# A change to a kernel

A Trainium2 kernel in raw Bass. Each change is traced through the code before it is run; then its result is given, and at the end why.

## The inputs

From the reference program:

~~~python
kernel_name = 'mk_xattn_seq_d4_seqx_r8_bc9e06'
~~~

The reference program's inputs, by name, type and shape:

~~~text
x: float32 [32, 64, 256]
ctx_2048: float32 [32, 64, 256]
mask_1x1xSxS2_fc1: float32 [1, 1, 64, 64]
mask_Bx1xSxS2_ff1: float32 [32, 1, 64, 64]
L0_xattn_w_qk: float32 [64, 64]
L0_xattn_w_v: float32 [64, 64]
L0_xattn_b_v: float32 [64]
L0_xattn_w_t: float32 [64, 64]
L0_xattn_b_t: float32 [64]
L1_xattn_ln1_s: float32 [256]
L1_xattn_ln1_b: float32 [256]
L1_xattn_w_qkv: float32 [256, 768]
L1_xattn_b_qkv: float32 [768]
L1_xattn_w_ao: float32 [256, 256]
L1_xattn_b_ao: float32 [256]
L1_xattn_ln2_s: float32 [256]
L1_xattn_ln2_b: float32 [256]
L1_xattn_w_q: float32 [256, 256]
L1_xattn_b_q: float32 [256]
L1_xattn_w_kv: float32 [256, 512]
L1_xattn_b_kv: float32 [512]
L1_xattn_w_co: float32 [256, 256]
L1_xattn_b_co: float32 [256]
L1_xattn_ln3_s: float32 [256]
L1_xattn_ln3_b: float32 [256]
L1_xattn_w1: float32 [256, 1024]
L1_xattn_b1: float32 [1024]
L1_xattn_w2: float32 [1024, 256]
L1_xattn_b2: float32 [256]
L2_xattn_ln1_s: float32 [256]
L2_xattn_ln1_b: float32 [256]
L2_xattn_w_qkv: float32 [256, 768]
L2_xattn_b_qkv: float32 [768]
L2_xattn_w_ao: float32 [256, 256]
L2_xattn_b_ao: float32 [256]
L2_xattn_ln2_s: float32 [256]
L2_xattn_ln2_b: float32 [256]
L2_xattn_w_q: float32 [256, 256]
L2_xattn_b_q: float32 [256]
L2_xattn_w_kv: float32 [256, 512]
L2_xattn_b_kv: float32 [512]
L2_xattn_w_co: float32 [256, 256]
L2_xattn_b_co: float32 [256]
L2_xattn_ln3_s: float32 [256]
L2_xattn_ln3_b: float32 [256]
L2_xattn_w1: float32 [256, 1024]
L2_xattn_b1: float32 [1024]
L2_xattn_w2: float32 [1024, 256]
L2_xattn_b2: float32 [256]
L3_xattn_ln1_w: float32 [256]
L3_xattn_ln1_b: float32 [256]
L3_xattn_ln2_w: float32 [256]
L3_xattn_ln2_b: float32 [256]
L3_xattn_maa_x: float32 [256]
L3_xattn_maa_w1: float32 [256, 160]
L3_xattn_maa_w2: float32 [5, 32, 256]
L3_xattn_maa_stack: float32 [5, 256]
L3_xattn_time_decay: float32 [256]
L3_xattn_decay_w1: float32 [256, 64]
L3_xattn_decay_w2: float32 [64, 256]
L3_xattn_faaaa: float32 [32, 8]
L3_xattn_Wr: float32 [256, 256]
L3_xattn_Wk: float32 [256, 256]
L3_xattn_Wv: float32 [256, 256]
L3_xattn_Wg: float32 [256, 256]
L3_xattn_Wo: float32 [256, 256]
L3_xattn_gn_w: float32 [256]
L3_xattn_gn_b: float32 [256]
L3_xattn_ffn_maa_k: float32 [256]
L3_xattn_ffn_maa_r: float32 [256]
L3_xattn_ffn_Wk: float32 [256, 256]
L3_xattn_ffn_Wr: float32 [256, 256]
L3_xattn_ffn_Wv: float32 [256, 256]
~~~

## The kernel

This version passes the check below. Parts that the changes do not touch are left out, as marked.

~~~python
from contextlib import ExitStack
import numpy as np
import concourse.bass as bass
from concourse import mybir
F32 = mybir.dt.float32
ALU = mybir.AluOpType
ACT = mybir.ActivationFunctionType
AX = mybir.AxisListType.X
P = 128
B, S, D = 32, 64, 256
T = B * S
NP = 4
GT = NP * P
GB = GT // S
NG = T // GT
NC = D // P
NH, HD = 16, 16
NPAIR = NH // 2
PF = 2 * HD
NR = P // PF
NPP = NPAIR // 2
VW = PF + 1
DFF = 1024
NJ = DFF // P
LAYERS = 2
TURNS = LAYERS * NG
# ... lines 27 to 30 left out
SETS = {"first": 3, "middle": 3, "last": 4}
# ... lines 32 to 40 left out
WL, WL_SETS, WL_COLS = packed(first=(("qk", 2 * D), ("v", D)), middle=(("ao", D), ("k2", D), ("v2", D), ("q2", D)),
                              last=(("co", D), ("w1", DFF)))
VL, VL_SETS, VL_COLS = packed(first=(("ln1_s", 2), ("ln1_b", 2), ("bq", 4), ("bk", 2)),
                              middle=(("ln2_s", 2), ("ln2_b", 2), ("bq2", 4), ("bk2", 2)),
                              last=(("ln3_s", 2), ("ln3_b", 2), ("b1", NJ)))
RL, RL_SETS, RL_COLS = packed(first=(("bv", D),), middle=(("bao", D), ("bv2", D), ("bco", D)), last=(("b2", D),))
# ... lines 47 to 56 left out
def build(nc, io):
    ctx = ExitStack()
    with ctx:
        def sb(name, *shape):
            return ctx.enter_context(nc.sbuf_tensor(name, [P, *shape], F32))
        ps = ctx.enter_context(nc.psum_tensor("ps", [P, 8, 512], F32))
        x_mid = nc.dram_tensor("x_mid", [T, D], F32, kind="Internal").ap()
        sem = lambda n: ctx.enter_context(nc.semaphore(n))
        ld_b, ld_c = sem("ld_b"), sem("ld_c")
        ld_set = {s: sem("ld_" + s) for s in SETS}
        sizes_b = {"self_q": (NC, GB, 2, S), "self_k": (NC, GB, NR, S), "self_v": (GB, NPP, 2 * VW)}
# ... lines 68 to 70 left out
        area = sb("area", max(sum(map(size, sizes_b.values())), sum(map(size, sizes_c.values()))))
# ... lines 72 to 78 left out
        with ExitStack() as layer_ctx:
            def sb(name, *shape):
                return layer_ctx.enter_context(nc.sbuf_tensor(name, [P, *shape], F32))
            weights |= {
                "wl": sb("wl", NC, WL_COLS), "w2": sb("w2", NJ, D), "vl": sb("vl", VL_COLS), "rl": sb("rl", RL_COLS),
# ... lines 84 to 88 left out
def load_set(w, io, layer, s):
    wl, vl, rl = (slice(*spans[s]) for spans in (WL_SETS, VL_SETS, RL_SETS))
# ... lines 91 to 104 left out
def phase_a(nc, io, ps, w, x_mid, ld_b, ld_set):
    ctx = ExitStack()
    with ctx:
# ... lines 108 to 130 left out
        def _(sp):
# ... lines 132 to 140 left out
            with sp.Fori(0, NG - 1) as it:
# ... lines 142 to 149 left out
            sp.wait_ge(out_ok, NP * NG)
            sp.dma_start(o_rows[NG - 1], x_out[:, :, :]).then_inc(stored, 16)
            sp.wait_ge(stored, 16 * NG)
        @block.gpsimd
        def _(pool):
# ... lines 155 to 158 left out
            with pool.Fori(0, NG) as it:
                pool.wait_ge(out_free, it + 1)
                for p in range(NP):
                    pool.wait_ge(gate_ok, NP * it + p + 1)
                    pool.tensor_tensor(x_out[:, p, :], x_keep[:, p, :], gate[:, p % 2, :], ALU.add).then_inc(out_ok, 1)
        @block.tensor
        def _(pe):
            pe.wait_ge(ld_w, 16 * 3)
            with pe.Fori(0, NG) as it:
# ... lines 168 to 179 left out
                def energy(p):
# ... lines 181 to 183 left out
                    for j in range(2):
                        for b in range(2):
                            h = slice(b * S, (b + 1) * S)
# ... lines 187 to 222 left out
        def _(act):
            act.wait_ge(ld_w, 16 * 3)
            with act.Fori(0, NG) as it:
# ... lines 226 to 230 left out
                def exps(p):
# ... lines 232 to 234 left out
                    for i in range(4):
                        a = act.activation(att[:, p % 2, i, :], ps[:, EN + 2 * (p % 2) + i // 2, (i % 2) * D:(i % 2 + 1) * D],
                                           ACT.Exp, bias=neg_max[:, p, i:i + 1], accum_out=row_sum[:, p, i:i + 1])
                    a.then_inc(exp_ok, 1)
                def relu(p):
# ... lines 240 to 242 left out
                    act.activation(gate[:, p % 2, :], ps[:, TPS, 0:D], ACT.Relu, bias=bt[:, 0:1]).then_inc(gate_ok, 1)
# ... lines 244 to 257 left out
        def _(dve):
            dve.wait_ge(ld_w, 16 * 3)
            with dve.Fori(0, NG) as it:
# ... lines 261 to 265 left out
                def values(p):
                    dve.wait_ge(xv_ps, NP * it + p + 1)
                    dve.tensor_tensor(xv_b[:, p % 2, :].rearrange("q (j c) -> q j c", j=2),
                                      ps[:, XV, 0:D].rearrange("q (j c) -> q j c", j=2),
                                      bv[:, :].unsqueeze(1).broadcast_to([P, 2, P]), ALU.add).then_inc(xvb_ok, 1)
# ... lines 271 to 281 left out
                def difference(p):
                    dve.wait_ge(xr_ps, NP * it + p + 1)
                    dve.tensor_scalar(col_inv[:, p % 2, :], ps[:, XR, D:2 * D], 1e-7, None, ALU.add).then_inc(eps_ok, 1)
# ... lines 285 to 293 left out
                values(0)
                for p in range(NP):
                    row_max(p)
                    scale_values(p)
                    if p + 1 < NP:
                        values(p + 1)
# ... lines 300 to 302 left out
def phase_b(nc, io, ps, w, x_mid, ld_b, ld_c, ld_set):
    ctx = ExitStack()
    with ctx:
# ... lines 306 to 309 left out
        def sems(n, name):
            return [sem(f"{name}{i + 1}") for i in range(n)]
        x_in, x_cur, x_mlp, x_out = sb("x_in", NP, D), sb("x_cur", NP, D), sb("x_mlp", NP, D), sb("x_out", NP, D)
        enc = sb("enc", NC, GT)
# ... lines 314 to 317 left out
        hT = sb("hT", NC, GT)
        qM = [w["self_q"], sb("cross_q", NC, GB, 2, S)]
        kB = [w["self_k"], sb("cross_k", NC, GB, NR, S)]
        vP = [w["self_v"], sb("cross_v", GB, NPP, 2 * VW)]
        sc = sb("sc", 2, 2, NPAIR, S)
        neg_max = sb("neg_max", 2, 2 * NPAIR)
        pT = sb("pT", 2, NPP, P)
        inv_sum, c_tok = sb("inv_sum", 2, NPAIR), sb("c_tok", 2, P)
        cT = sb("cT", 2, GT)
        pre, poly = sb("pre", 4, GT), sb("poly", 4, GT)
        act_g = sb("act_g", NJ, GT)
# ... lines 329 to 335 stand in the diff
        pT_ps, pT_ok, v_sum_ps, inv_ok, tok_ok, c_ps, c_ok = (sem(n) for n in ("pT_ps", "pT_ok", "v_sum_ps", "inv_ok", "tok_ok", "c_ps", "c_ok"))
        o_ps, res_ok = sem("o_ps"), sem("res_ok")
        hid_ps, pre_ok, sq_ok, poly_ok, arg_ok, th_ok, g_ok = (sem(n) for n in ("hid_ps", "pre_ok", "sq_ok", "poly_ok", "arg_ok", "th_ok", "g_ok"))
        m_ps, out_ok = sem("m_ps"), sem("out_ok")
        rows = x_mid.rearrange("(g p q) d -> g q p d", p=NP, q=P)
        enc_cols = io["ctxT"].rearrange("(c p) (g t) -> g p c t", p=P, g=NG)
        mask_rows = io["cross_mask"].rearrange("(g b q) k -> g q b k", b=GB, q=S)
        def weight(n, c, a=0, b=None):
            lo, hi = WL[n]
            return w["wl"][:, c, lo + a:hi if b is None else lo + b]
        def vec(n, i, f=slice(0, P)):
            return w["vl"][f, VL[n][0] + i:VL[n][0] + i + 1]
        def row(n):
            return w["rl"][:, slice(*RL[n])]
        def tile(a, n, p):
            return (2 * n + a) * NP + p
        def after(engine, semaphore, count):
            if not (isinstance(count, int) and count == 0):
# ... lines 354 to 359 stand in the diff
            def one(view, group):
                return view[bass.ds(group, 1)].rearrange("g p c t -> (g p) c t")
            def load_enc(n, src):
                sp.wait_ge(v_ps[1], 2 * n)
                sp.dma_start(enc[:, :, :], src).then_inc(ld_enc, 16)
            def load_mask(n, src):
# ... lines 366 to 368 left out
            def load_x(n, src):
                sp.wait_ge(res_ok, tile(0, n, 0) - NP)
# ... lines 371 to 379 left out
            def mark_ready(s, layer):
                sp.wait_ge(ld_set[s], 16 * SETS[s] * (layer + 1))
                sp.sem_inc(ready[s], NG)
            sp.dma_start(x_in[:, :, :], rows[0]).then_inc(ld_x, 16)
            sp.dma_start(enc[:, :, :], enc_cols[0]).then_inc(ld_enc, 16)
# ... lines 385 to 389 left out
            load_x(1, rows[1])
            with sp.Fori(0, NG - 2) as it:
                load_enc(it + 1, one(enc_cols, it + 1))
                load_mask(it + 1, one(mask_rows, it + 1))
                load_x(it + 2, one(rows, it + 2))
                store(it, one(rows, it))
# ... lines 396 to 403 stand in the diff
            mark_ready("first", 1)
# ... lines 405 to 412 stand in the diff
            load_x(n + 2, rows[1])
            store(n, rows[n])
            reload("last")
            mark_ready("last", 1)
            with sp.Fori(NG, TURNS - 2) as it:
                load_enc(it + 1, one(enc_cols, it - (NG - 1)))
                load_mask(it + 1, one(mask_rows, it - (NG - 1)))
                load_x(it + 2, one(rows, it - (NG - 2)))
                store(it, one(rows, it - NG))
            n = TURNS - 2
            load_enc(n + 1, enc_cols[NG - 1])
            load_mask(n + 1, mask_rows[NG - 1])
            store(n, rows[NG - 2])
# ... lines 426 to 428 left out
            store(TURNS - 1, rows[NG - 1])
        @block.gpsimd
        def _(pool):
            pool.wait_ge(smask_ok, 2)
            pool.wait_ge(zero_ok, N_ZERO)
            def add_bias(ln, n, p):
                if ln < 2:
                    pool.wait_ge(xc_ok[ln], NP * n + p + 1 if ln == 0 else tile(0, n, p) + 1)
                    x = (x_in, x_cur)[ln]
                    pool.tensor_tensor(x[:, p, :], x[:, p, :], row(("bao", "bco")[ln]), ALU.add).then_inc(bias_ok[ln], 1)
                else:
                    pool.wait_ge(res_ok, tile(1, n, p) + 1)
                    pool.wait_ge(out_ok, NP * n + NP)
                    pool.tensor_tensor(x_mlp[:, p, :], x_cur[:, p, :], row("b2"), ALU.add).then_inc(bias_ok[ln], 1)
            def add_mask(a, n, p):
                pool.wait_ge(mul_ok, tile(a, n, p) + 1)
# ... lines 445 to 450 left out
                pool.tensor_tensor(t, t, m, ALU.add).then_inc(add_ok, 1)
# ... lines 452 to 457 left out
            def cube(n, j):
                pool.wait_ge(poly_ok, NJ * n + j + 1)
                pool.tensor_tensor(poly[:, j % 4, :], poly[:, j % 4, :], pre[:, j % 4, :], ALU.mult).then_inc(arg_ok, 1)
            def cross(n, nxt):
                add_mask(1, n, 0)
                add_mask(1, n, 1)
                pool.wait_ge(ready["last"], n + 1)
                if nxt is not None:
                    pool.wait_ge(ready["middle"], nxt + 1)
                for p in range(NP):
# ... lines 468 to 473 left out
                    if nxt is not None:
                        if p >= 2:
                            add_mask(0, nxt, p - 2)
                        add_bias(0, nxt, p)
                if nxt is None:
                    inv_std(1, n, NP - 1)
                    add_bias(2, n, NP - 1)
                    for j in range(NJ):
                        cube(n, j)
            def self_attention(n, last):
                if last is None:
                    add_mask(0, n, 0)
                    add_mask(0, n, 1)
                    pool.wait_ge(ready["middle"], n + 1)
                    for p in range(NP):
                        add_bias(0, n, p)
                cubes = ((), (0, 1), (2, 3, 4), (5, 6)) if last is not None else ((),) * NP
                for p in range(NP):
                    if p >= 1:
                        inv_std(0, n, p - 1)
                    elif last is not None:
# ... lines 495 to 497 left out
                    if p == 0 and last is not None:
# ... lines 499 to 505 left out
                if last is not None:
                    cube(last, NJ - 1)
# ... lines 508 to 516 left out
        @block.tensor
        def _(pe):
            pe.wait_ge(ld_b, 16 * N_B_CONST)
            pe.wait_ge(zero_ok, N_ZERO)
            def project_T(name, rhs, c, done, first=0, bank=YB):
                for k in range(NC):
# ... lines 523 to 534 stand in the diff
            def norm_T(ln, n):
                for p in range(NP):
                    pe.wait_ge(xc_ok[min(ln, 1)], (NP * n if ln == 0 else tile(ln - 1, n, 0)) + p + 1)
                    for c in range(NC):
                        mm = pe.transpose(ps[:, NORM_BANK[ln] + c, p * P:(p + 1) * P], xc[:, p, c * P:(c + 1) * P], w["ident"][:, :])
                mm.then_inc(ln_ps[ln], 1)
# ... lines 541 to 546 stand in the diff
                if c == 0:
                    pe.wait_ge(h_ok[0], 2 * n + 2)
                    pe.wait_ge(ready["first"], n + 1)
                project_T("qk", hT, c, q_ps[0])
            def keys_1(n, c):
# ... lines 552 to 579 stand in the diff
                        mm = pe.matmul(ps[:, SC + b, c * D:(c + 1) * D], qM[a][:, c, 2 * p + b, :, :].rearrange("f h q -> f (h q)"),
                                       kB[a][:, c, 2 * p + b, :, :].rearrange("f r k -> f (r k)"), start=True, stop=True)
                mm.then_inc(sc_ps, 1)
            def probs_T(a, n, p):
                pe.wait_ge(exp_ok, tile(a, n, p) + 1)
                for b in range(2):
# ... lines 586 to 589 left out
            def times_v(a, n, p):
                if p == 0:
                    pe.wait_ge(v_ok[a], 2 * n + 2)
                pe.wait_ge(pT_ok, 2 * tile(a, n, p) + 2)
                after(pe, c_ok, tile(a, n, p))
                after(pe, res_ok, tile(a, n, p))
# ... lines 596 to 605 left out
            def out_project(a, n, p):
                if p == 0:
                    pe.wait_ge(ready[("middle", "last")[a]], n + 1)
                pe.wait_ge(c_ok, tile(a, n, p) + 1)
                for par in range(2):
                    mm = pe.matmul(ps[:, OUT, 0:D], cT[:, par, p * P:(p + 1) * P], weight(("ao", "co")[a], par),
                                   start=(par == 0), stop=(par == 1))
# ... lines 613 to 620 stand in the diff
            def hidden(n, j):
                if j < 2:
                    pe.wait_ge(h_ok[2], 2 * n + 2)
                else:
                    pe.wait_ge(sq_ok, NJ * n + j - 1)
                for k in range(NC):
# ... lines 627 to 640 stand in the diff
            def cross(n, nxt):
                beside = nxt is not None
                if beside:
                    first_norm_T(nxt)
                scores(1, n, 0)
                if beside:
                    queries_1(nxt, 0)
                scores(1, n, 1)
# ... lines 649 to 670 stand in the diff
                    third_norm_T(n, None)
                    hidden(n, 0)
                    hidden(n, 1)
# ... lines 674 to 680 stand in the diff
                    scores(0, n, 0)
                    scores(0, n, 1)
                for p in range(NP):
                    probs_T(0, n, p)
                    if p >= 1:
                        out_project(0, n, p - 1)
                    elif beside:
                        out_project(1, last, NP - 1)
                    if beside and p == 1:
                        third_norm_T(last, n)
# ... lines 691 to 713 stand in the diff
            for c in range(2):
                queries_1(0, c)
            for c in range(2):
# ... lines 717 to 722 stand in the diff
                self_attention(it + 1, it)
            cross(TURNS - 1, None)
        @block.scalar
        def _(act):
            act.wait_ge(ld_b, 16 * N_B_CONST)
            act.wait_ge(zero_ok, N_ZERO)
            def norm_out(ln, n):
                act.wait_ge(ready[("first", "middle", "last")[ln]], n + 1)
                act.wait_ge(ln_ps[ln], n + 1)
                for c in range(NC):
                    act.activation(hT[:, c, :], ps[:, (YB, CX, YB)[ln] + c, :], ACT.Identity, bias=vec(f"ln{ln + 1}_b", c),
                                   scale=vec(f"ln{ln + 1}_s", c)).then_inc(h_ok[ln], 1)
            def queries(a, n, c):
                act.wait_ge(q_ps[a], 2 * n + c + 1)
# ... lines 737 to 749 stand in the diff
                act.activation(t, t, ACT.Exp).then_inc(exp_ok, 1)
            def copy_pT(a, n, p):
                for b in range(2):
                    act.wait_ge(pT_ps, 2 * tile(a, n, p) + b + 1)
                    act.activation(pT[:, b, :, :].rearrange("k i q -> k (i q)"), ps[:, PT + b, :], ACT.Copy).then_inc(pT_ok, 1)
            def copy_cT(a, n, p):
# ... lines 756 to 758 left out
            def pre_square(n, j):
                act.wait_ge(hid_ps, NJ * n + j + 1)
                if j >= 4:
                    act.wait_ge(g_ok, NJ * n + j - 3)
                act.activation(pre[:, j % 4, :], ps[:, YB + j % 2, :], ACT.Identity, bias=vec("b1", j)).then_inc(pre_ok, 1)
                act.activation(poly[:, j % 4, :], ps[:, YB + j % 2, :], ACT.Square, bias=vec("b1", j)).then_inc(sq_ok, 1)
            def tanh(n, j):
                act.wait_ge(arg_ok, NJ * n + j + 1)
                t = poly[:, j % 4, :]
                act.activation(t, t, ACT.Tanh, scale=GELU_C).then_inc(th_ok, 1)
            def cross(n, nxt):
                beside = nxt is not None
                if beside:
                    norm_out(0, nxt)
                    queries(0, nxt, 0)
# ... lines 774 to 788 stand in the diff
                    pre_square(n, 0)
                    for j in range(NJ):
                        if j + 1 < NJ:
                            pre_square(n, j + 1)
                        tanh(n, j)
            def self_attention(n, last):
                beside = last is not None
                if not beside:
                    exps(0, n, 0)
                for p in range(NP):
                    if p >= 1:
                        copy_cT(0, n, p - 1)
                    elif beside:
                        copy_cT(1, last, NP - 1)
# ... lines 803 to 812 stand in the diff
                            tanh(last, 0)
                        elif p == 2:
                            pre_square(last, 2)
                            tanh(last, 1)
                            pre_square(last, 3)
                            tanh(last, 2)
                            pre_square(last, 4)
                        elif p == 3:
# ... lines 821 to 826 left out
                if beside:
                    pre_square(last, 7)
                    tanh(last, 6)
                    tanh(last, 7)
                norm_out(1, n)
# ... lines 832 to 840 stand in the diff
                self_attention(it + 1, it)
            cross(TURNS - 1, None)
        @block.vector
        def _(dve):
            for a in range(2):
                dve.memset(kB[a][:, :, :, :, :], 0.0).then_inc(zero_ok, 1)
                dve.memset(vP[a][:, :, :, :], 0.0).then_inc(zero_ok, 1)
            dve.wait_ge(zero_ok, 4)
            for a in range(2):
                for odd in range(2):
                    dve.memset(vP[a][odd * S:(odd + 1) * S, :, :, odd * VW + PF:odd * VW + VW], 1.0).then_inc(zero_ok, 1)
# ... lines 852 to 856 left out
            dve.tensor_scalar(self_add[:, :], w["self_mask"][:, :], 10000.0, -10000.0, ALU.mult, ALU.add).then_inc(smask_ok, 1)
            dve.wait_ge(smask_ok, 2)
            def stats(s, count, src, tiles):
                for p in tiles:
                    dve.bn_stats(bn[:, p, :], src[:, p, :]).then_inc(bn_ok[s], 1)
                dve.wait_ge(bn_ok[s], count + tiles[-1] + 1)
# ... lines 863 to 865 left out
                for p in tiles:
                    dve.wait_ge(mv_ok[s], count + p + 1)
                    dve.tensor_scalar(var[:, p:p + 1], mv[:, p, 1:2], EPS, None, ALU.add).then_inc(var_ok[s], 1)
            def norm(s, count, src, p):
                dve.wait_ge(rstd_ok[s], count + p + 1)
                dve.tensor_scalar(xc[:, p, :], src[:, p, :], mv[:, p, 0:1], rstd[:, p:p + 1], ALU.subtract, ALU.mult).then_inc(xc_ok[s], 1)
            def first_norm(n):
                dve.wait_ge(ld_x, 16 * n + 16)
                stats(0, NP * n, x_in, range(NP))
                if not isinstance(n, int):
# ... lines 876 to 895 stand in the diff
                dve.wait_ge(ld_mask, 32 * n + 32)
                dve.tensor_scalar(cross_mul[:, :, :], raw_mask[:, :, :], HD ** -0.5, None, ALU.mult).then_inc(cmask_ok, 1)
                dve.tensor_scalar(cross_add[:, :, :], raw_mask[:, :, :], 10000.0, -10000.0, ALU.mult, ALU.add).then_inc(cmask_ok, 1)
                dve.wait_ge(cmask_ok, 2 * n + 2)
            def mask(a, n, p):
                dve.wait_ge(sc_ps, tile(a, n, p) + 1)
                if a == 0:
                    dve.tensor_tensor(sc[:, p % 2, :, :, :].rearrange("q b i k -> q (b i) k"),
                                      ps[:, SC:SC + 2, :].rearrange("q b (i k) -> q (b i) k", k=S),
                                      self_mul[:, :].unsqueeze(1).broadcast_to([P, 2 * NPAIR, S]), ALU.mult).then_inc(mul_ok, 1)
                else:
                    dve.tensor_tensor(sc[:, p % 2, :, :, :], ps[:, SC:SC + 2, :].rearrange("q b (i k) -> q b i k", k=S),
                                      cross_mul[:, 2 * p:2 * p + 2, :].unsqueeze(2).broadcast_to([P, 2, NPAIR, S]),
                                      ALU.mult).then_inc(mul_ok, 1)
            def subtract_max(a, n, p):
                dve.wait_ge(add_ok, tile(a, n, p) + 1)
                t = sc[:, p % 2, :, :, :].rearrange("q b i k -> q (b i) k")
                dve.tensor_reduce(neg_max[:, p % 2, :], t, AX, ALU.max, negate=True).then_inc(max_ok, 1)
                dve.wait_ge(max_ok, tile(a, n, p) + 1)
                dve.tensor_tensor(t, t, neg_max[:, p % 2, :].unsqueeze(2).broadcast_to([P, 2 * NPAIR, S]), ALU.add).then_inc(sub_ok, 1)
            def normalize(a, n, p):
                dve.wait_ge(v_sum_ps, tile(a, n, p) + 1)
                pairs = ps[:, CX:CX + 2, 0:NPAIR * VW].rearrange("q b (i v) -> q b i v", v=VW)
                dve.reciprocal(inv_sum[:, :, :], pairs[:, :, :, PF:VW].rearrange("q b i v -> q b (i v)")).then_inc(inv_ok, 1)
                dve.wait_ge(inv_ok, tile(a, n, p) + 1)
                for par in range(2):
                    h = slice(par * S, (par + 1) * S)
# ... lines 923 to 926 left out
            def residual(a, n, p):
# ... lines 928 to 931 left out
                dve.tensor_tensor(x_cur[:, p, :], ps[:, OUT, 0:D], (x_in, x_cur)[a][:, p, :], ALU.add).then_inc(res_ok, 1)
                dve.wait_ge(res_ok, tile(a, n, p) + 1)
# ... lines 934 to 936 left out
            def cubic(n, j):
                dve.wait_ge(sq_ok, NJ * n + j + 1)
                t = poly[:, j % 4, :]
                dve.tensor_scalar(t, t, 0.044715, 1.0, ALU.mult, ALU.add).then_inc(poly_ok, 1)
            def gelu(n, j):
                dve.wait_ge(th_ok, NJ * n + j + 1)
                dve.scalar_tensor_tensor(act_g[:, j, :], poly[:, j % 4, :], 1.0, pre[:, j % 4, :], ALU.add, ALU.mult).then_inc(g_ok, 1)
            def result(n, p):
# ... lines 945 to 948 left out
                dve.scalar_tensor_tensor(x_out[:, p, :], ps[:, YB + p % 2, 0:D], 0.5, x_mlp[:, p, :], ALU.mult, ALU.add).then_inc(out_ok, 1)
            def cross(n, nxt):
                beside = nxt is not None
                if beside:
                    first_norm(nxt)
                mask(1, n, 0)
                mask(1, n, 1)
                subtract_max(1, n, 0)
                subtract_max(1, n, 1)
                if beside:
                    dve.wait_ge(ready["first"], nxt + 1)
                for p in range(NP):
                    if p >= 1:
# ... lines 962 to 983 stand in the diff
                    cubic(n, 0)
                    for j in range(NJ):
                        if j + 1 < NJ:
                            cubic(n, j + 1)
                        gelu(n, j)
                    for p in range(NP):
                        result(n, p)
            def self_attention(n, last):
                beside = last is not None
                if not beside:
                    mask(0, n, 0)
                    mask(0, n, 1)
                    subtract_max(0, n, 0)
                    subtract_max(0, n, 1)
                for p in range(NP):
                    if p >= 1:
# ... lines 1000 to 1006 stand in the diff
                        gelu(last, 0)
                        cubic(last, 2)
                    if beside and p == 3:
                        gelu(last, 3)
                        cubic(last, 5)
                    if p >= 1:
                        behind(0, n, p - 1)
                    elif beside:
                        behind(1, last, NP - 1)
# ... lines 1016 to 1021 stand in the diff
                        if p == 1:
                            cubic(last, 0)
                            cubic(last, 1)
                        elif p == 2:
                            cubic(last, 3)
                            gelu(last, 1)
                            gelu(last, 2)
                            cubic(last, 4)
                        elif p == 3:
                            gelu(last, 4)
                            cubic(last, 6)
# ... lines 1033 to 1054 stand in the diff
            with dve.Fori(0, TURNS - 1) as it:
                cross(it, it + 1)
                self_attention(it + 1, it)
            cross(TURNS - 1, None)
def phase_c(nc, io, ps, w, x_mid, ld_c):
    ctx = ExitStack()
    with ctx:
# ... lines 1062 to 1093 left out
        dec_ok, dexp_ok, decay_ok, k_ok, v_ok, r_ok, th_ok, gg_ok = (sem(n) for n in ("dec_ok", "dexp_ok", "decay_ok", "k_ok", "v_ok", "r_ok", "th_ok", "gg_ok"))
        ruk_ok, ruk_ps, vb_ps, kv_ok, st_ok, rs_ok, red_ps, bonus_ok, att_ok = (sem(n) for n in ("ruk_ok", "ruk_ps", "vb_ps", "kv_ok", "st_ok", "rs_ok", "red_ps", "bonus_ok", "att_ok"))
        mean_ps, dm_ok, sqr_ok, var_ps, gvar_ok, grstd_ok, nrm_ok, gn_ok, o_ok = (sem(n) for n in ("mean_ps", "dm_ok", "sqr_ok", "var_ps", "gvar_ok", "grstd_ok", "nrm_ok", "gn_ok", "o_ok"))
        o_ps, res_ok, ff_in_ok, kk_ps, relu_ok, kk_ok, rr_ps, rr_ok, ff_ps, ff_ok, out_ok = (sem(n) for n in ("o_ps", "res_ok", "ff_in_ok", "kk_ps", "relu_ok", "kk_ok", "rr_ps", "rr_ok", "ff_ps", "ff_ok", "out_ok"))
        rows = x_mid.rearrange("(g p q) d -> g q p d", p=NP, q=P)
        out_rows = io["out"].rearrange("(g p q) d -> g q p d", p=NP, q=P)
        def weight(n, c, a=0, b=None):
            lo, hi = WC[n]
            return w["wc"][:, c, lo + a:hi if b is None else lo + b]
        def vec(n, c):
            return w["vc"][:, VC[n] + c:VC[n] + c + 1]
# ... lines 1105 to 1110 left out
        def _(sp):
# ... lines 1112 to 1122 left out
            with sp.Fori(0, NG - 1) as it:
# ... lines 1124 to 1126 left out
                sp.wait_ge(res_ok, NP * it + NP)
                sp.dma_start(x_in[:, :, :], rows[bass.ds(it + 1, 1)].rearrange("g q p d -> (g q) p d")).then_inc(ld_x, 16)
                store(it)
            store(NG - 1)
        @block.gpsimd
        def _(pool):
            pool.wait_ge(const_ok, 3)
            with pool.Fori(0, NG) as it:
# ... lines 1135 to 1137 left out
                inv_std(0, slice(0, NP))
                for n in range(NMAA):
                    for c in range(NC):
                        pool.wait_ge(mix_ok, NMAA * NC * it + n * NC + c + 1)
                        t = seqs(x5[:, n % 2, c, :])
                        pool.tensor_tensor(t, t, xn[0][:, c, :, 1:S + 1], ALU.add).then_inc(x5_ok, 1)
# ... lines 1144 to 1148 left out
                for p in range(NP):
                    inv_std(1, slice(p, p + 1))
        @block.tensor
        def _(pe):
            pe.wait_ge(ld_c, 16 * N_C_CONST)
            with pe.Fori(0, NG) as it:
# ... lines 1155 to 1160 left out
                def mix(n):
                    i = ORDER[n]
                    src, first = (w["maa2a"], RMAA * i) if i < 4 else (w["maa2b"], 0)
                    f = slice(first, first + RMAA)
# ... lines 1165 to 1169 left out
                def bank_free(m):
# ... lines 1171 to 1175 left out
                    elif old <= 2:
                        pe.wait_ge(dexp_ok, NC * it + old)
                    else:
                        pe.wait_ge((k_ok, v_ok, r_ok)[(old - 3) // 2], NC * it + (old - 3) % 2 + 1)
# ... lines 1180 to 1189 left out
                for i, (rows_, bank) in enumerate(((P, MAA), (RMAA, MAA + 1))):
                    for k in range(NC):
                        mm = pe.matmul(ps[0:rows_, bank, :], weight("maa1", k, i * P, i * P + rows_), xx[:, k, :],
# ... lines 1193 to 1220 left out
                pe.wait_ge(v_ok, NC * it + NC)
# ... lines 1222 to 1239 left out
                for p in range(NP):
                    if p >= 2:
                        pe.wait_ge(res_ok, NP * it + p - 1)
# ... lines 1243 to 1265 left out
        def _(act):
            act.wait_ge(ld_c, 16 * N_C_CONST)
            act.wait_ge(const_ok, 3)
            with act.Fori(0, NG) as it:
                def norm_out(ln, scale, bias):
                    act.wait_ge(ln_ps, 2 * it + ln + 1)
                    for c in range(NC):
                        act.activation(xn[ln][:, c, :, 1:S + 1], seqs(ps[:, LN + c, :]), ACT.Identity, bias=vec(bias, c), scale=vec(scale, c)).then_inc(xn_ok, 1)
# ... lines 1274 to 1283 left out
                for c in range(NC):
                    act.wait_ge(proj_ps, OUTS * it + 2 + c)
                    act.activation(dexp[:, c, :], ps[:, PROJ + 1 + c, :], ACT.Exp, bias=vec("decay", c)).then_inc(dexp_ok, 1)
# ... lines 1287 to 1289 left out
                for dst, ok, m in ((kF, k_ok, 3), (vF, v_ok, 5), (rF, r_ok, 7)):
# ... lines 1291 to 1299 left out
                for c in range(NC):
                    act.wait_ge(var_ps, NC * it + c + 1)
                    act.activation(gn_var[:, c, :], ps[:, VAR + c, :], ACT.Ln, bias=eps[:, 0:1]).then_inc(gvar_ok, 1)
# ... lines 1303 to 1305 left out
                for c in range(NC):
                    act.wait_ge(nrm_ok, NC * it + c + 1)
                    act.activation(nrm[:, c, :], nrm[:, c, :], ACT.Identity, bias=vec("gn_b", c), scale=vec("gn_w", c)).then_inc(gn_ok, 1)
# ... lines 1309 to 1319 left out
        def _(dve):
# ... lines 1321 to 1325 left out
            with dve.Fori(0, NG) as it:
                def stats(ln, src, tiles):
# ... lines 1328 to 1334 left out
                    for p in tiles:
                        dve.wait_ge(mv_ok, n + p + 1)
                        dve.tensor_scalar(var[:, p:p + 1], mv[:, p, 1:2], EPS, None, ALU.add).then_inc(var_ok, 1)
# ... lines 1338 to 1351 left out
                for c in range(NC):
                    dve.wait_ge(sx_ok, 2 * NC * it + c + 1)
                    dve.scalar_tensor_tensor(seqs(xx[:, c, :]), seqs(sx[:, c, :]), vec("maa_x", c), xn[0][:, c, :, 1:S + 1], ALU.mult, ALU.add).then_inc(xx_ok, 1)
                for n in range(NMAA):
                    if n >= 2:
                        dve.wait_ge(proj_ps, OUTS * it + PROJ_DONE[n - 2])
                    for c in range(NC):
                        m = n * NC + c
                        dve.wait_ge(mix_ps, NMAA * NC * it + m + 1)
                        dve.scalar_tensor_tensor(x5[:, n % 2, c, :], ps[:, MIX + m % 4, :], vec(f"st{ORDER[n]}", c), sx[:, c, :], ALU.add, ALU.mult).then_inc(mix_ok, 1)
                for c in range(NC):
                    dve.wait_ge(r_ok, NC * it + c + 1)
                    dve.wait_ge(k_ok, NC * it + c + 1)
                    dve.scalar_tensor_tensor(ruk[:, c, :], rF[:, c, :], vec("u", c), kF[:, c, :], ALU.mult, ALU.mult).then_inc(ruk_ok, 1)
# ... lines 1366 to 1368 left out
                def scan(n):
# ... lines 1370 to 1372 left out
                    dve.tensor_tensor_scan(st[:, n % 3, :], decay[:, n // RS, :, :].rearrange("f b t -> f (b t)"),
                                           kv[:, n, :, :].rearrange("f b t -> f (b t)"), 0.0, ALU.mult, ALU.add).then_inc(st_ok, 1)
# ... lines 1375 to 1381 left out
                for c in range(NC):
                    dve.wait_ge(th_ok, NC * it + c + 1)
                    dve.scalar_tensor_tensor(gg[:, c, :], th[:, c, :], 1.0, ps[:, PROJ + (9 + c) % 4, :], ALU.add, ALU.mult).then_inc(gg_ok, 1)
# ... lines 1385 to 1387 left out
                for c in range(NC):
                    dve.wait_ge(bonus_ok, NC * it + c + 1)
                    dve.wait_ge(red_ps, NS * it + (c + 1) * RS)
                    dve.tensor_tensor(att[:, c, :], ps[:, RED + c, :], ruk[:, c, :], ALU.add).then_inc(att_ok, 1)
# ... lines 1392 to 1400 left out
                def residual(p):
                    dve.wait_ge(o_ps, NP * it + p + 1)
                    dve.tensor_tensor(x_cur[:, p, :], ps[:, OUT + p % 2, 0:D], x_in[:, p, :], ALU.add).then_inc(res_ok, 1)
                    dve.wait_ge(res_ok, NP * it + p + 1)
# ... lines 1405 to 1411 left out
                for i, mixer in enumerate(("fmk", "fmr")):
                    for c in range(NC):
                        dve.wait_ge(sx_ok, 2 * NC * it + NC + c + 1)
                        dve.scalar_tensor_tensor(seqs(x5[:, i, c, :]), seqs(sx[:, c, :]), vec(mixer, c), xn[1][:, c, :, 1:S + 1], ALU.mult, ALU.add).then_inc(ff_in_ok, 1)
                dve.wait_ge(out_free, it + 1)
                for p in range(NP):
                    dve.wait_ge(ff_ps, NP * it + p + 1)
                    dve.wait_ge(rr_ok, NP * it + p + 1)
                    dve.scalar_tensor_tensor(ff[:, p % 2, :], rr[:, p, :], 1.0, ps[:, FF + p % 2, 0:D], ALU.add, ALU.mult).then_inc(ff_ok, 1)
                    dve.wait_ge(ff_ok, NP * it + p + 1)
                    dve.scalar_tensor_tensor(x_out[:, p, :], ff[:, p % 2, :], 0.5, x_cur[:, p, :], ALU.mult, ALU.add).then_inc(out_ok, 1)
def kernel(**inputs):
# ... lines 1424 to 1457 left out
    for n in ("L1_xattn_", "L2_xattn_"):
        g = lambda k: a[n + k]
        wl.append(np.concatenate([g("w_qkv")[:, 0:2 * D], by(PF, g("w_qkv")[:, 2 * D:]), by(HD, g("w_ao").T).T, g("w_kv")[:, 0:D],
                                  by(PF, g("w_kv")[:, D:]), g("w_q"), by(HD, g("w_co").T).T, g("w1")], 1))
# ... lines 1462 to 1465 left out
        rl.append(np.concatenate([by(PF, g("b_qkv")[2 * D:]), g("b_ao"), by(PF, g("b_kv")[D:]), g("b_co"), g("b2")]))
# ... lines 1467 to 1475 left out
    s0 = ctx3[:, 2:2 + RS, :].reshape(NG, GB, NC, P, RS)
    lay["s0"] = s0.transpose(0, 3, 2, 4, 1).reshape(NG, P, NC * RS * GB)
    lay["prev"] = ctx3[:, 0:2, :].reshape(NG, GB, 2, NC, P).transpose(0, 4, 2, 3, 1).reshape(NG, P, 2 * NC * GB)
# ... lines 1479 to 1495 left out
~~~

## The check

Each version is built for the chip and then run in the instruction-level simulator with its race detector on. The run must end, and the outputs must be finite and agree with the reference within bounds. A version can fail by a data race, a semaphore race, a deadlock, NaN or inf, wrong values, a read of memory that it has not written, or a refusal by the build. The simulator fills memory that was never written with NaN and refuses most reads of bytes that still belong to an earlier tile.

## Change 1, to the kernel above

~~~diff
--- before.py
+++ after.py
@@ -329,7 +329,7 @@
         ld_x, ld_enc, ld_mask, stored, out_free = (sem(n) for n in ("ld_x", "ld_enc", "ld_mask", "stored", "out_free"))
         ready = {n: sem("ready_" + n) for n in SETS}
         zero_ok, smask_ok, cmask_ok = sem("zero_ok"), sem("smask_ok"), sem("cmask_ok")
-        q_ps, q_ok, k_ps, k_low_ok, k_high_ok, v_ps, v_ok = (sems(2, n) for n in ("q_ps", "q_ok", "k_ps", "k_low_ok", "k_high_ok", "v_ps", "v_ok"))
+        q_ps, q_ok, k_ps, k_ok, v_ps, v_ok = (sems(2, n) for n in ("q_ps", "q_ok", "k_ps", "k_ok", "v_ps", "v_ok"))
         bn_ok, mv_ok, var_ok, rstd_ok, xc_ok = (sems(2, n) for n in ("bn_ok", "mv_ok", "var_ok", "rstd_ok", "xc_ok"))
         ln_ps, h_ok, bias_ok = sems(3, "ln_ps"), sems(3, "h_ok"), sems(3, "bias_ok")
         sc_ps, mul_ok, add_ok, max_ok, sub_ok, exp_ok = (sem(n) for n in ("sc_ps", "mul_ok", "add_ok", "max_ok", "sub_ok", "exp_ok"))
@@ -354,6 +354,7 @@
                 engine.wait_ge(semaphore, count)
         SC, PT, CX, YB = 0, 2, 4, 6
         CT, OUT = CX, CX + 1
+        V2_BANK = (YB, SC + 1)
         block = ctx.enter_context(nc.Block())
         @block.sync
         def _(sp):
@@ -396,8 +397,8 @@
             n = NG - 2
             load_enc(n + 1, enc_cols[n + 1])
             load_mask(n + 1, mask_rows[n + 1])
-            sp.wait_ge(q_ok[0], 4 * NG)
-            sp.wait_ge(v_ok[0], 2 * NG)
+            for done, count in ((q_ok, 4), (k_ok, 2), (v_ok, 2)):
+                sp.wait_ge(done[0], count * NG)
             reload("first")
             load_x(n + 2, rows[0])
             store(n, rows[n])
@@ -405,8 +406,8 @@
             n = NG - 1
             load_enc(n + 1, enc_cols[0])
             load_mask(n + 1, mask_rows[0])
-            sp.wait_ge(q_ok[1], 4 * NG)
-            sp.wait_ge(v_ok[1], 2 * NG)
+            for done, count in ((q_ok, 4), (k_ok, 2), (v_ok, 2)):
+                sp.wait_ge(done[1], count * NG)
             sp.wait_ge(bias_ok[1], NP * NG)
             reload("middle")
             mark_ready("middle", 1)
@@ -523,12 +524,12 @@
                     mm = pe.matmul(ps[:, bank + c, :], weight(name, k, first + c * P, first + (c + 1) * P), rhs[:, k, :],
                                    start=(k == 0), stop=(k == NC - 1))
                 mm.then_inc(done, 1)
-            def project_v(name, lhs, half, done):
+            def project_v(name, lhs, half, done, bank):
                 for b in range(GB // 2):
                     t = (half * GB // 2 + b) * S
                     for odd in range(2):
                         for k in range(NC):
-                            mm = pe.matmul(ps[odd * S:(odd + 1) * S, YB + half, b * P:(b + 1) * P], lhs[:, k, t:t + S],
+                            mm = pe.matmul(ps[odd * S:(odd + 1) * S, bank, b * P:(b + 1) * P], lhs[:, k, t:t + S],
                                            weight(name, k, odd * P, (odd + 1) * P), start=(k == 0), stop=(k == NC - 1))
                 mm.then_inc(done, 1)
             NORM_BANK = (YB, CX, YB)
@@ -541,6 +542,7 @@
             def first_norm_T(n):
                 if not isinstance(n, int):
                     pe.wait_ge(out_ok, NP * n)
+                after(pe, k_ok[1], 2 * n)
                 after(pe, v_ok[1], 2 * n)
                 norm_T(0, n)
             def queries_1(n, c):
@@ -552,28 +554,29 @@
                 pe.wait_ge(q_ok[0], 4 * n + 2 * c + 2)
                 project_T("qk", hT, c, k_ps[0], first=D)
             def values_1(n, half):
-                pe.wait_ge((k_low_ok, k_high_ok)[half][0], n + 1)
-                project_v("v", hT, half, v_ps[0])
-            def keys_2(n, c, last):
+                pe.wait_ge(k_ok[0], 2 * n + half + 1)
+                project_v("v", hT, half, v_ps[0], YB + half)
+            def keys_2(n, c):
                 if c == 0:
                     pe.wait_ge(ld_enc, 16 * n + 16)
                     pe.wait_ge(ready["middle"], n + 1)
-                if c == 0 or last is None:
-                    pe.wait_ge(v_ok[0], 2 * n + c + 1)
-                else:
-                    pe.wait_ge(sq_ok, NJ * last + NJ)
+                pe.wait_ge(v_ok[0], 2 * n + c + 1)
                 project_T("k2", enc, c, k_ps[1])
             def values_2(n, half):
-                pe.wait_ge((k_low_ok, k_high_ok)[half][1], n + 1)
-                project_v("v2", enc, half, v_ps[1])
+                if half == 0:
+                    pe.wait_ge(k_ok[1], 2 * n + 1)
+                else:
+                    pe.wait_ge(mul_ok, tile(1, n, 0))
+                project_v("v2", enc, half, v_ps[1], V2_BANK[half])
             def queries_2(n, c):
                 pe.wait_ge(h_ok[1], 2 * n + 2)
                 project_T("q2", hT, c, q_ps[1], bank=PT)
             def scores(a, n, p):
                 if p == 0:
                     pe.wait_ge(q_ok[a], 4 * n + 4)
-                    pe.wait_ge(k_low_ok[a], n + 1)
-                    pe.wait_ge(k_high_ok[a], n + 1)
+                    pe.wait_ge(k_ok[a], 2 * n + 2)
+                    if a == 1:
+                        pe.wait_ge(v_ok[1], 2 * n + 2)
                 after(pe, mul_ok, tile(a, n, p))
                 for b in range(2):
                     for c in range(NC):
@@ -613,8 +616,8 @@
                 mm.then_inc(o_ps, 1)
             def third_norm_T(n, nxt):
                 if nxt is not None:
-                    pe.wait_ge(k_low_ok[1], nxt + 1)
-                    pe.wait_ge(v_ok[0], 2 * nxt + 2)
+                    pe.wait_ge(v_ok[1], 2 * nxt + 1)
+                    pe.wait_ge(k_ok[1], 2 * nxt + 2)
                 else:
                     pe.wait_ge(out_ok, NP * n + NP)
                 norm_T(2, n)
@@ -627,14 +630,12 @@
                     mm = pe.matmul(ps[:, YB + j % 2, :], weight("w1", k, j * P, (j + 1) * P), hT[:, k, :],
                                    start=(k == 0), stop=(k == NC - 1))
                 mm.then_inc(hid_ps, 1)
-            def mlp_out(n, p, nxt):
-                if p == 0:
-                    pe.wait_ge(g_ok, NJ * n + NJ)
+            def mlp_out(n, p):
                 if p >= 2:
                     pe.wait_ge(out_ok, NP * n + NP + p - 1)
-                elif nxt is not None:
-                    pe.wait_ge(v_ok[1], 2 * nxt + p + 1)
                 for j in range(NJ):
+                    if p == 0:
+                        pe.wait_ge(g_ok, NJ * n + j + 1)
                     mm = pe.matmul(ps[:, YB + p % 2, 0:D], act_g[:, j, p * P:(p + 1) * P], w["w2"][:, j, :],
                                    start=(j == 0), stop=(j == NJ - 1))
                 mm.then_inc(m_ps, 1)
@@ -649,22 +650,18 @@
                 if beside:
                     queries_1(nxt, 1)
                     keys_1(nxt, 0)
+                    keys_1(nxt, 1)
                 for p in range(NP):
                     probs_T(1, n, p)
                     if p >= 1:
                         out_project(1, n, p - 1)
                     if p + 2 < NP:
                         scores(1, n, p + 2)
-                    elif beside and p + 2 == NP:
-                        scores(0, nxt, 0)
+                    elif beside:
+                        scores(0, nxt, p + 2 - NP)
                     times_v(1, n, p)
                     if beside:
-                        if p == 0:
-                            keys_1(nxt, 1)
-                        elif p + 1 < NP:
-                            values_1(nxt, p - 1)
-                        else:
-                            scores(0, nxt, 1)
+                        (values_1, values_1, keys_2, keys_2)[p](nxt, p % 2)
                     result_T(1, n, p)
                 if not beside:
                     out_project(1, n, NP - 1)
@@ -674,7 +671,7 @@
                     for j in range(2, NJ):
                         hidden(n, j)
                     for p in range(NP):
-                        mlp_out(n, p, None)
+                        mlp_out(n, p)
             def self_attention(n, last):
                 beside = last is not None
                 if not beside:
@@ -691,23 +688,20 @@
                     if p + 2 < NP:
                         scores(0, n, p + 2)
                     times_v(0, n, p)
-                    if p == 0:
-                        keys_2(n, 0, last)
-                    elif beside:
-                        for j in ((0, 1, 2), (3, 4, 5), (6, 7))[p - 1]:
+                    if beside:
+                        for j in ((), (0, 1, 2), (3, 4, 5, 6), (7,))[p]:
                             hidden(last, j)
+                    if p % 3 == 0:
+                        values_2(n, p // 3)
                     result_T(0, n, p)
-                keys_2(n, 1, last)
                 out_project(0, n, NP - 1)
-                values_2(n, 0)
-                values_2(n, 1)
                 if beside:
-                    mlp_out(last, 0, n)
-                    mlp_out(last, 1, n)
+                    mlp_out(last, 0)
+                    mlp_out(last, 1)
                 norm_T(1, n)
                 if beside:
-                    mlp_out(last, 2, n)
-                    mlp_out(last, 3, n)
+                    mlp_out(last, 2)
+                    mlp_out(last, 3)
                 queries_2(n, 0)
                 queries_2(n, 1)
             first_norm_T(0)
@@ -717,6 +711,8 @@
                 keys_1(0, c)
             for half in range(2):
                 values_1(0, half)
+            for c in range(2):
+                keys_2(0, c)
             self_attention(0, None)
             with pe.Fori(0, TURNS - 1) as it:
                 cross(it, it + 1)
@@ -737,13 +733,13 @@
                 for par in range(2):
                     act.activation(qM[a][:, c, :, par, :], ps[:, (YB, PT)[a] + c, :].rearrange("f (b q) -> f b q", q=S), ACT.Identity,
                                    bias=vec(("bq", "bq2")[a], 2 * c + par), scale=w["parity"][:, par:par + 1]).then_inc(q_ok[a], 1)
-            def keys_low(a, n):
-                act.wait_ge(k_ps[a], 2 * n + 1)
+            def keys(a, n, c):
+                act.wait_ge(k_ps[a], 2 * n + c + 1)
                 for r in range(NR):
                     f = slice(r * PF, (r + 1) * PF)
-                    op = act.activation(kB[a][f, 0, :, r, :], ps[f, YB, :].rearrange("f (b k) -> f b k", k=S), ACT.Identity,
-                                        bias=vec(("bk", "bk2")[a], 0, f))
-                op.then_inc(k_low_ok[a], 1)
+                    op = act.activation(kB[a][f, c, :, r, :], ps[f, YB + c, :].rearrange("f (b k) -> f b k", k=S), ACT.Identity,
+                                        bias=vec(("bk", "bk2")[a], c, f))
+                op.then_inc(k_ok[a], 1)
             def exps(a, n, p):
                 act.wait_ge(sub_ok, tile(a, n, p) + 1)
                 t = sc[:, p % 2, :, :, :].rearrange("q b i k -> q (b i k)")
@@ -774,15 +770,18 @@
                     queries(0, nxt, 1)
                 exps(1, n, 0)
                 if beside:
-                    keys_low(0, nxt)
+                    keys(0, nxt, 0)
                 for p in range(NP):
                     if p >= 1:
                         copy_cT(1, n, p - 1)
                     copy_pT(1, n, p)
+                    if beside and p == 0:
+                        keys(0, nxt, 1)
                     if p + 1 < NP:
                         exps(1, n, p + 1)
                     elif beside:
                         exps(0, nxt, 0)
+                        keys(1, nxt, 0)
                 if not beside:
                     copy_cT(1, n, NP - 1)
                     norm_out(2, n)
@@ -803,10 +802,10 @@
                     copy_pT(0, n, p)
                     if p + 1 < NP:
                         exps(0, n, p + 1)
-                    if p == 0:
-                        keys_low(1, n)
                     if beside:
-                        if p == 1:
+                        if p == 0:
+                            keys(1, n, 1)
+                        elif p == 1:
                             norm_out(2, last)
                             pre_square(last, 0)
                             pre_square(last, 1)
@@ -832,9 +831,12 @@
                 queries(1, n, 0)
                 queries(1, n, 1)
             norm_out(0, 0)
+            act.wait_ge(ready["middle"], 1)
             queries(0, 0, 0)
             queries(0, 0, 1)
-            keys_low(0, 0)
+            for a in range(2):
+                for c in range(2):
+                    keys(a, 0, c)
             self_attention(0, None)
             with act.Fori(0, TURNS - 1) as it:
                 cross(it, it + 1)
@@ -876,20 +878,13 @@
                     dve.wait_ge(ln_ps[1], n)
                 for p in range(NP):
                     norm(0, NP * n, x_in, p)
-            def keys_high(a, n):
-                dve.wait_ge(k_ps[a], 2 * n + 2)
-                for r in range(NR):
-                    f = slice(r * PF, (r + 1) * PF)
-                    op = dve.tensor_scalar(kB[a][f, 1, :, r, :], ps[f, YB + 1, :].rearrange("f (b k) -> f b k", k=S),
-                                           vec(("bk", "bk2")[a], 1, f), None, ALU.add)
-                op.then_inc(k_high_ok[a], 1)
             def values(a, n, half):
                 dve.wait_ge(v_ps[a], 2 * n + half + 1)
                 for odd in range(2):
                     h = slice(odd * S, (odd + 1) * S)
                     r = row(("bv", "bv2")[a])[h, odd * P:(odd + 1) * P]
                     op = dve.tensor_tensor(vP[a][h, 4 * half:4 * half + 4, :, odd * VW:odd * VW + PF],
-                                           ps[h, YB + half, :].rearrange("k (b i e) -> k b i e", b=4, e=PF),
+                                           ps[h, (YB + half, V2_BANK[half])[a], :].rearrange("k (b i e) -> k b i e", b=4, e=PF),
                                            r.rearrange("k (i e) -> k i e", e=PF).unsqueeze(1).broadcast_to([S, 4, NPP, PF]), ALU.add)
                 op.then_inc(v_ok[a], 1)
             def cross_masks(n):
@@ -962,22 +957,17 @@
                         residual(1, n, p - 1)
                     if p + 2 < NP:
                         mask(1, n, p + 2)
-                    elif beside and p + 2 == NP:
-                        mask(0, nxt, 0)
-                    if beside and p == 1:
-                        keys_high(0, nxt)
-                    elif beside and p >= 2:
-                        values(0, nxt, p - 2)
+                    elif beside:
+                        mask(0, nxt, p + 2 - NP)
+                    if beside and 1 <= p <= 2:
+                        values(0, nxt, p - 1)
                     if p >= 1:
                         behind(1, n, p - 1)
                     normalize(1, n, p)
                     if p + 2 < NP:
                         subtract_max(1, n, p + 2)
                     elif beside:
-                        if p + 2 == NP:
-                            subtract_max(0, nxt, 0)
-                        else:
-                            mask(0, nxt, 1)
+                        subtract_max(0, nxt, p + 2 - NP)
                 if not beside:
                     residual(1, n, NP - 1)
                     behind(1, n, NP - 1)
@@ -1000,7 +990,6 @@
                         residual(0, n, p - 1)
                     elif beside:
                         residual(1, last, NP - 1)
-                        subtract_max(0, n, 1)
                     if p + 2 < NP:
                         mask(0, n, p + 2)
                     if beside and p == 2:
@@ -1016,6 +1005,8 @@
                     normalize(0, n, p)
                     if p == 0:
                         cross_masks(n)
+                        dve.wait_ge(ready["middle"], n + 1)
+                        values(1, n, 0)
                     if p + 2 < NP:
                         subtract_max(0, n, p + 2)
                     if beside:
@@ -1033,22 +1024,17 @@
                             gelu(last, 5)
                 if beside:
                     cubic(last, 7)
+                    gelu(last, 6)
                 residual(0, n, NP - 1)
-                if beside:
-                    gelu(last, 6)
-                dve.wait_ge(ready["middle"], n + 1)
-                keys_high(1, n)
                 if beside:
                     gelu(last, 7)
                 behind(0, n, NP - 1)
-                values(1, n, 0)
                 values(1, n, 1)
                 if beside:
                     for p in range(NP):
                         result(last, p)
             dve.wait_ge(ready["first"], 1)
             first_norm(0)
-            keys_high(0, 0)
             values(0, 0, 0)
             values(0, 0, 1)
             self_attention(0, None)
~~~

### Trace

1. Hunks in order, with banks SC=0,1, PT=2,3, CX=4,5, YB=6,7.
 - Semaphores: `k_low_ok`/`k_high_ok` become one `k_ok`.
 - `V2_BANK = (YB, SC + 1)` is banks 6 and 1.
 - sync: the waits before `reload("first")` and `reload("middle")` add `k_ok` at 2*NG.
 - `project_v` takes a bank.
 - `first_norm_T` adds a wait on `k_ok[1]`.
 - `values_1`, `keys_2`, `values_2` and `scores`: new waits; values_2 half 1 goes to bank 1.
 - `third_norm_T`: waits on `v_ok[1]` 2nxt+1 and `k_ok[1]` 2nxt+2.
 - `mlp_out`: the wait on `g_ok` 8n+8 becomes 8n+j+1 per matmul, and the bank wait for p<2 goes.
 - PE cross and self_attention: keys_1, values_1, keys_2 and values_2 move earlier; hidden is regrouped.
 - scalar: `keys(a,n,c)` does both chunks. vector: `keys_high` goes; masks, values and gelu move.

2. Counts of `k_ok`. `keys` increments once per chunk, so turn n ends at 2n+2. `scores` waits `2 * n + 2`, `values_1` waits `2 * n + half + 1`, and sync waits 8 for NG=4. All increments come from ScalarE in order of c. The counts agree. ScalarE writes `kB[a][f, c, ...]` from `ps[f, YB + c, :]` with a bias at the same partitions, an ordinary fp32 PSUM read. Legal.

3. Banks 6 and 7 in cross(n, nxt). first_norm_T(nxt) writes both after `k_ok[1]` and `v_ok[1]` reach 2*nxt. queries_1 follows `h_ok[0]`; keys_1(c) waits `q_ok[0]` 4nxt+2c+2, so bank 6+c has been read. values_1(half) waits k_ok[0] 2nxt+half+1. keys_2(c) waits v_ok[0] 2nxt+c+1. values_2(nxt,0) waits k_ok[1] 2nxt+1. third_norm_T waits for both the value read of bank 6 and the key read of bank 7. Each write follows the read of its bank.

4. Bank 1 for values_2(n,1). Is the last score there read? The wait is `mul_ok` ≥ tile(1,n,0) = 8n+4, and mask(0,n,3) brings the count to 8n+4. For n=0 that is 4. The next writer, scores(1,n,0), waits `v_ok[1]` 2n+2, after VectorE's read. Closed.

5. SBUF reuse.
 - kB[1] chunk 0 for nxt is written at the end of ScalarE's cross, after k_ps[1] from keys_2(nxt,0), issued at PE p=2. The last reader, scores(1,n,3), is issued at p=1. The Trainium skill (the TensorE page) states that MATMULs start and complete in program order, so this holds.
 - sc slot 1: mask(0,nxt,1) waits sc_ps of a matmul issued after probs_T(1,n,3). Same closure.
 - enc: load_enc waits v_ps[1], raised after keys_2 and values_2.

6. Could the early keys_2(NG,0) deadlock at the layer change? It needs ready["middle"] ≥ NG+1. Sync needs q_ok[1]=16, k_ok[1]=8, v_ok[1]=8 and bias_ok[1]=16. The first three are met by the end of self_attention(NG-1). The bias adds wait only on xc_ok[1] of its self tiles. No cycle.

7. Deadlock inside self_attention(n,last). PE p=2 issues hidden 3..6; hidden(6) waits sq_ok 8last+5, i.e. pre_square(4). That sits in ScalarE's p=2 branch behind tanh(1) and tanh(2), and needs g_ok from gelu(0). cubic(2) and gelu(0) precede normalize(0,n,2), which needs only times_v, issued before hidden. hidden(7) needs pre_square(5), which does not wait for result_T(0,n,3). gelu(6) before residual(0,n,3) needs tanh(6), hence pre_square(7) and hidden(7), issued in PE's p=3. No cycle in the printed lines. DVE values(1,n,0) at p=0 needs values_2(n,0), issued after times_v(0,n,0) with k_ok[1] already raised at the end of cross. Closed too.

8. `mlp_out(n,0)`: who has read bank 6 before its first write? Bank 6 last held hidden(6), read by pre_square(6): `act.activation(pre..., ps[:, YB + j % 2, :]...)` and the Square. The former wait of 8n+8 on `g_ok` implied pre_square(6) and (7) through gelu. Now the j=0 matmul waits `g_ok` ≥ 8n+1, which is gelu(0) only.

9. Beside case: between hidden(last,7) and mlp_out(last,0) comes out_project(0,n,3), waiting c_ok tile(0,n,3)+1. ScalarE's copy_cT(0,n,3) and pre_square(6) are in lines 821 to 826, left out. If the copy follows pre_square(6), ScalarE's strict FIFO orders the read. This place is not decided by printed lines.

10. Last turn, cross(7, None), n=7. PE order is hidden(7,2..7), then directly mlp_out(7,0). hidden(7,7) waits `sq_ok` ≥ 56+6 = 62, meaning squares of j=0..5. The next instruction into bank 6 is mlp_out j=0 with `g_ok` ≥ 57, its p<2 branch having no other wait. ScalarE runs pre_square(0), then pre_square(j+1), tanh(j); pre_square(6) comes after tanh(4), itself after pre_square(5).
 PE therefore knows sq 5 and gelu 0. Neither implies pre_square(6), which needs sq_ok ≥ 63.

11. Does anything else close it? pre_square(6) waits hid_ps 8n+7 and g_ok 8n+3, which orders it after hidden(6), not before mlp_out. The matmul at j=3 and later waits on g_ok do not protect the write at j=0. hidden(7) writes bank 7, so its duration is only a delay. During it ScalarE must finish tanh(4), the Identity and the Square, each 512 columns; tanh(4) also waits for the cubic and GpSimd's cube. Overlap is plausible in time, and no semaphore excludes it. `start=True` at j=0 overwrites columns 0:256, which the Square still reads. The Trainium skill (the PSUM page) further says TensorE writing and ScalarE reading one bank and quadrant at once is a PSUM_COLLISION.

12. Bank 7 in the same turn: mlp_out(7,1) follows mlp_out(7,0)'s j=7 wait, g_ok ≥ 64, which implies pre_square(7). Closed. act_g reads are covered per j by `g_ok` 8n+j+1.

13. Weighing: projections, bank 1 and the reload waits close. The one open fault is the removed protection of bank 6 in the final MLP: PE writes it after g_ok 57 and sq_ok 62 while pre_square(7,6) may be reading it. The expected failure is a data race on PSUM bank 6.

Verdict before the run: it fails with a data race (chance of passing: 10 in 100).

### Result

The version failed with a data race.

~~~text
PsumBankConflict: PSUM bank conflict (core 0): DVE READ(ps) and the earlier PE WRITE(ps) both use PSUM bank 5, partitions 0-31, and nothing orders them: the earlier instruction is PE instruction #458 and engine DVE is only synchronized with PE instructions through #452.
Prior Instruction I-1112 :  PE Matmult out=[dt.float32@ps_set+2816:[[4096, 128], [1, 128]]] in=[dt.float32@ident_set:[[128, 128], [1, 128]], dt.float32@b_xc_set+640:[[1024, 128], [1, 128]]] start_tensor_calc=True stop_tensor_calc=True is_transpose=True tile_size=(128, 128) tile_position=(0, 0) 
Current Instruction I-2463 : DVE TensorTensor wait:S[b_bias_ok1]>=4 out=[dt.float32@b_x_cur_set+768:[[1024, 128], [1, 256]]] in=[dt.float32@ps_set+2560:[[4096, 128], [1, 256]], dt.float32@b_x_in_set+768:[[1024, 128], [1, 256]]] op=AluOpType.add  update:S[b_res_ok]++1
~~~

## Trying a fix

The read is `residual(0, 0, 3)`: `x_in` offset 768 is p=3, and PSUM offset 2560 is column 0 of bank 5, `OUT`. The write is `norm_T(1, 0)` at p=2, c=1: `xc` offset 640, bank 5 column 256. Its waits on `xc_ok[1]` reach only token tile 2, so PE #458 can run while DVE knows PE only through #452, six transposes earlier. The p=0 and p=1 transposes even overwrite the columns that `residual` needs. Formerly `values_2(n, 1)` waited for `keys_high(1, n)`, which DVE ran after that residual; removing `keys_high` and moving `values_2` dropped this order. With `last` set, gelu 7 restores it. `norm_T(1, n)` needs the fourth `res_ok` of its turn. The same kind of slip, step 10's `mlp_out`, needs `sq_ok` through j=6.

~~~diff
--- before.py
+++ after.py
@@ -634,4 +634,6 @@
                 if p >= 2:
                     pe.wait_ge(out_ok, NP * n + NP + p - 1)
+                elif p == 0:
+                    pe.wait_ge(sq_ok, NJ * n + NJ - 1)
                 for j in range(NJ):
                     if p == 0:
@@ -699,4 +701,5 @@
                     mlp_out(last, 0)
                     mlp_out(last, 1)
+                pe.wait_ge(res_ok, tile(0, n, NP - 1) + 1)
                 norm_T(1, n)
                 if beside:
~~~

For turn 0 the new `res_ok` wait is 4, reached by exactly the read in the message; `out_project(0, n, 3)`, which feeds it, is already issued, so no cycle arises. The `sq_ok` wait of 8n+7 covers both reads of bank 6 by `pre_square(n, 6)`, and `hidden(n, 6)` precedes it on PE. The per-j `g_ok` waits and early projections stay. The remaining risk is a hidden fault involving left-out lines. Chance of passing: 85 in 100.

The patched version passed the check.

The run confirms that both waits together pass; it was not run on a chip. The `res_ok` wait cures the reported conflict and keeps the early projections. It also holds back the c=0 transposes into bank 4, an overlap that `residual` does not forbid. The `sq_ok` wait mends step 10's place, but no run tested that hunk alone, so the need for it rests on the code.

## Why change 1 failed

The deciding rule, which the message applies and the Trainium skill's PSUM page states, is that two engines need ordering on one bank and quadrant, even at different columns. Before the change, VectorE's program order after the residual, passed to PE through `k_high_ok`, gave that order in every turn; the opening call had no other protection. A chip would be harmed: a collision can occur there.

The trace in hindsight. The forecast of a data race was right, but not for the reported cause: the trace named bank 6 and the MLP, while the message names bank 5. Step 13 is false where it says "The one open fault is the removed protection of bank 6"; `norm_T(1, n)` against `residual(0, n, 3)` is also open, and no step examined it. Steps 8, 10 and 11 recount correctly, but no run reported that race: the failing run stopped earlier, and the patched version already waits for 63 on `sq_ok` in the last turn. Step 9 left the beside case to left-out lines, and step 7's order for `pre_square(5)` rests on left-out lines too.

To carry over. When a change moves a matmul group or drops its wait, list what that wait also guaranteed for later accesses to each shared PSUM bank, by any engine. Check this separately for each call that lacks the beside work, here the opening one and the last turn.
